# Start-up phase: tensor-engine warm-up products spread between the setup products, and the small bias-row loads moved to another DMA queue

A Trainium2 kernel in raw Bass, reviewed for correctness before it was run.

## The reference

~~~python
import numpy as np
import jax
import jax.numpy as jnp
def _softmax(x, axis=-1):
    return jax.nn.softmax(x, axis=axis)
def _gelu(x):
    return jax.nn.gelu(x, approximate=True)
def _silu(x):
    return jax.nn.silu(x)
def _sigmoid(x):
    return jax.nn.sigmoid(x)
def _layernorm(x, axis=-1, eps=1e-05):
    m = jnp.mean(x, axis=axis, keepdims=True)
    v = jnp.var(x, axis=axis, keepdims=True)
    return (x - m) / jnp.sqrt(v + eps)
def _scatter_add(tgt, idx, src, axis=0):
    return tgt.at[idx].add(src)
def _segment_sum(src, seg, n):
    return jax.ops.segment_sum(src, seg, n)
kernel_name = 'mk_adj_resnorm_d1_adj_r2_3b1262'
def setup_inputs(seed: int=0):
    np.random.seed(seed)
    _w = jnp.asarray
    def _rec_inputs():
        import jax
        import jax.numpy as jnp
        _gk = jax.random.key(seed)
        x = -0.0002928 + 1 * jax.random.normal(jax.random.fold_in(_gk, 1), (16, 512, 256), jnp.float32)
        _w = (1.0 + jnp.arange(512, dtype=jnp.float32)) ** (-0.5)
        _w = _w / _w.mean()
        _pij = jnp.clip(0.015625 * _w[:, None] * _w[None, :], 0.0, 1.0)
        _a = jax.random.uniform(jax.random.fold_in(_gk, 2), (16, 512, 512)) < _pij
        _a = jnp.logical_or(_a, jnp.swapaxes(_a, -1, -2))
        _a = jnp.logical_or(_a, jnp.eye(512, dtype=bool))
        _af = _a.astype(jnp.float32)
        _af = _af * jax.random.uniform(jax.random.fold_in(_gk, 3), (16, 512, 512), jnp.float32, 0.05, 1)
        adj = _af
        return (x, adj)
    x, adj = _rec_inputs()
    def _L0_gnn_setup():
        import jax, jax.numpy as jnp
        import numpy as np
        B, N, DIN, DOUT, K = (4, 1024, 256, 256, 3)
        key = jax.random.key(seed)
        ks = jax.random.split(key, 8)
        X = jax.random.normal(ks[0], (B, N, DIN), dtype=jnp.float32)
        A = jax.random.uniform(ks[1], (B, N, N), dtype=jnp.float32)
        Wv = jax.random.normal(ks[2], (DIN, DOUT), dtype=jnp.float32) * 0.02
        bv = jax.random.normal(ks[3], (DOUT,), dtype=jnp.float32) * 0.02
        aw = jax.random.normal(ks[4], (2 * DOUT, 1), dtype=jnp.float32) * 0.05
        ab = jax.random.normal(ks[5], (1,), dtype=jnp.float32) * 0.05
        Wk = jax.random.normal(ks[6], (K, DIN, DOUT), dtype=jnp.float32) * 0.02
        bk = jax.random.normal(ks[7], (K, DOUT), dtype=jnp.float32) * 0.02
        return {'X': X, 'A': A, 'Wv': Wv, 'bv': bv, 'aw': aw, 'ab': ab, 'Wk': Wk, 'bk': bk}
    _L0_gnn_all = _L0_gnn_setup()
    _L0_gnn_in = {k: v for k, v in _L0_gnn_all.items() if k in ('Wv', 'bv', 'aw', 'ab', 'Wk', 'bk')}
    del _L0_gnn_all
    return {'x': x, 'adj': adj, 'L0_gnn_Wv': _L0_gnn_in['Wv'], 'L0_gnn_bv': _L0_gnn_in['bv'], 'L0_gnn_aw': _L0_gnn_in['aw'], 'L0_gnn_ab': _L0_gnn_in['ab'], 'L0_gnn_Wk': _L0_gnn_in['Wk'], 'L0_gnn_bk': _L0_gnn_in['bk']}
def reference(x, adj, L0_gnn_Wv, L0_gnn_bv, L0_gnn_aw, L0_gnn_ab, L0_gnn_Wk, L0_gnn_bk):
    import jax
    import jax.numpy as jnp
    def _L0_gnn_ref(X, A, Wv, bv, aw, ab, Wk, bk):
        import jax, jax.numpy as jnp
        import numpy as np
        B, N, DIN, DOUT, K = (4, 1024, 256, 256, 3)
        d = Wv.shape[1]
        Xw = X @ Wv + bv
        sj = Xw @ aw[:d, 0]
        si = Xw @ aw[d:, 0]
        e = jax.nn.leaky_relu(sj[:, None, :] + si[:, :, None] + ab[0], negative_slope=0.2)
        alpha_matrix = A * jnp.exp(e)
        transition = alpha_matrix / (jnp.sum(alpha_matrix, axis=-1, keepdims=True) + 1e-12)
        H = jnp.zeros(X.shape[:-1] + (d,), dtype=X.dtype)
        Xk = X
        for k in range(Wk.shape[0]):
            H = H + Xk @ Wk[k] + bk[k]
            Xk = jnp.einsum('bij,bjd->bid', transition, Xk)
        return jax.nn.relu(H)
    x = _layernorm(x + _L0_gnn_ref(x, adj, L0_gnn_Wv, L0_gnn_bv, L0_gnn_aw, L0_gnn_ab, L0_gnn_Wk, L0_gnn_bk), axis=-1)
    return x
_drawn_inputs = setup_inputs
def setup_inputs(seed=0):
    import zlib
    import numpy as np
    out = dict(_drawn_inputs(seed))
    spreads = {}
    factors = {'L0_gnn_Wv': 4.355, 'L0_gnn_bv': 23.591, 'L0_gnn_aw': 4.428}
    for name, (base, spread) in spreads.items():
        noise = np.random.default_rng([zlib.crc32(name.encode()), seed]).standard_normal(out[name].shape)
        drawn = base * np.exp(spread * noise) if base else spread * noise
        out[name] = jnp.asarray(drawn.astype(out[name].dtype))
    for name, factor in factors.items():
        out[name] = (out[name] * factor).astype(out[name].dtype)
    return out
~~~

## The kernel before

This version passed the check below.

~~~python
from contextlib import ExitStack
import concourse.bass as bass
from concourse import mybir
ALU = mybir.AluOpType
ACT = mybir.ActivationFunctionType
F32 = mybir.dt.float32
F32R = mybir.dt.float32r
P = 128
ROWSUM_EPS = 1e-12
LN_EPS = 1e-5
PAR = 2
WARM_UP = 20
def build(nc, xT, adjT, x, WvT, a_bv, ab, Wk, bk, out):
    G, N, D = x.shape
    NB = N // P
    KB = D // P
    STEPS = Wk.shape[0]
    assert NB == 4 and KB == 2 and STEPS == 3 and G % 2 == 0
    WA = 2 * D
    WB = D + 2
    SJ, SI = D, D + 1
    U1 = D + 2
    PAIR = NB // 2
    HALF = N // 2
    xT_of = xT.rearrange("(q u) p k n -> q u p k n", u=PAR)
    adjT_of = adjT.rearrange("(q u) p b n -> q u p b n", u=PAR)
    x_of = x.rearrange("(q u) (p b) d -> q u p (b d)", u=PAR, b=NB)
    out_of = out.rearrange("(q u) (p b) d -> q u p (b d)", u=PAR, b=NB)
    def done(g4, n):
        return g4 + n
    with ExitStack() as ctx:
        def sb(name, shape, dt=F32):
            return ctx.enter_context(nc.sbuf_tensor(name, shape, dt))
        def ps(name, shape):
            return ctx.enter_context(nc.psum_tensor(name, shape, F32))
        def sem(name):
            return ctx.enter_context(nc.semaphore(name))
        w_raw = sb("w_raw", [P, KB, WA + WB])
        w_hi = sb("w_hi", [P, KB, WA + WB], F32R)
        w_lo = sb("w_lo", [P, KB, WA + WB], F32R)
        wvT = sb("wvT", [P, KB, D])
        a_bv_sb = sb("a_bv_sb", [P, KB, 3])
        bk_sb = sb("bk_sb", [STEPS, D])
        ab_sb = sb("ab_sb", [1, 1])
        ones = sb("ones", [P, P])
        bias_row = sb("bias_row", [P, WB])
        ident = sb("ident", [P, P])
        xT_in = [sb(f"xT_in{u}", [P, KB, N]) for u in range(PAR)]
        adj_in = [sb(f"adj_in{u}", [P, NB, N]) for u in range(PAR)]
        x_in = [sb(f"x_in{u}", [P, NB, D]) for u in range(PAR)]
        xT_hi = [sb(f"xT_hi{u}", [P, KB, N], F32R) for u in range(PAR)]
        xT_lo = [sb(f"xT_lo{u}", [P, KB, N], F32R) for u in range(PAR)]
        g0s = [sb(f"g0s{u}", [P, NB, WB]) for u in range(PAR)]
        g1 = [sb(f"g1_{u}", [P, NB, D]) for u in range(PAR)]
        factors = [sb(f"factors{u}", [P, NB, 2]) for u in range(PAR)]
        g2_hi = [sb(f"g2_hi{u}", [P, NB, U1], F32R) for u in range(PAR)]
        g2_lo = [sb(f"g2_lo{u}", [P, NB, U1], F32R) for u in range(PAR)]
        alpha = sb("alpha", [P, NB, N])
        al_hi = [sb(f"al_hi{u}", [P, NB, N], F32R) for u in range(PAR)]
        al_lo = [sb(f"al_lo{u}", [P, NB, N], F32R) for u in range(PAR)]
        denom = sb("denom", [P, NB])
        rcp = [sb(f"rcp{u}", [P, NB]) for u in range(PAR)]
        rcp_f = sb("rcp_f", [P, NB])
        v = [sb(f"v{u}", [P, NB, D]) for u in range(PAR)]
        v_hi = [sb(f"v_hi{u}", [P, NB, D], F32R) for u in range(PAR)]
        v_lo = [sb(f"v_lo{u}", [P, NB, D], F32R) for u in range(PAR)]
        h = sb("h", [P, NB, D])
        y = [sb(f"y{u}", [P, NB, D]) for u in range(PAR)]
        y_sum = sb("y_sum", [P, NB])
        warm = sb("warm", [P, 1])
        dev_sum = sb("dev_sum", [P, NB])
        minus_half = sb("minus_half", [P, PAIR])
        var_eps = sb("var_eps", [P, NB])
        minus_mean = sb("minus_mean", [P, NB])
        rstd = sb("rstd", [P, NB])
        shift = sb("shift", [P, NB])
        res = [sb(f"res{u}", [P, NB, D]) for u in range(PAR)]
        ps_a = ps("ps_a", [P, 2, WA])
        ps_b = ps("ps_b", [P, 512])
        ps_z = ps("ps_z", [P, N])
        ps_u = ps("ps_u", [P, NB, 512])
        w_loaded = sem("w_loaded")
        w12_loaded = sem("w12_loaded")
        v_loaded = sem("v_loaded")
        x0_loaded = sem("x0_loaded")
        rows_loaded = sem("rows_loaded")
        xT_loaded = [sem(f"xT_loaded{u}") for u in range(PAR)]
        adj_loaded = [sem(f"adj_loaded{u}") for u in range(PAR)]
        x_loaded = [sem(f"x_loaded{u}") for u in range(PAR)]
        stored = [sem(f"stored{u}") for u in range(PAR)]
        zeroed = sem("zeroed")
        ident_ready = sem("ident_ready")
        score_done = sem("score_done")
        bias_done = sem("bias_done")
        setup = sem("setup")
        w_hi_ready = sem("w_hi_ready")
        w_ready = sem("w_ready")
        xh_ready = sem("xh_ready")
        x_split = sem("x_split")
        wa_done = sem("wa_done")
        wb_done = sem("wb_done")
        g1_ready = sem("g1_ready")
        g2_ready = sem("g2_ready")
        g0s_ready = sem("g0s_ready")
        z_done = sem("z_done")
        factors_done = sem("factors_done")
        fh_ready = sem("fh_ready")
        f_ready = sem("f_ready")
        rcpf_done = sem("rcpf_done")
        exp_done = sem("exp_done")
        alpha_done = sem("alpha_done")
        alh_ready = sem("alh_ready")
        al_ready = sem("al_ready")
        t1_done = sem("t1_done")
        denom_done = sem("denom_done")
        rcp_done = sem("rcp_done")
        v_done = sem("v_done")
        vh_ready = sem("vh_ready")
        v_ready = sem("v_ready")
        t2_done = sem("t2_done")
        h_done = sem("h_done")
        y_done = sem("y_done")
        mean_done = sem("mean_done")
        dev_done = sem("dev_done")
        eps_done = sem("eps_done")
        rstd_done = sem("rstd_done")
        norm_ready = sem("norm_ready")
        res_ready = sem("res_ready")
        last_half = sem("last_half")
        block = ctx.enter_context(nc.Block())
        LOOPED = 4 * (G - 2)
        @block.sync
        def _(sp):
            def load_xT(q, u, first=False):
                if not first:
                    sp.wait_ge(x_split, done(8 * q + 4 * u, -4))
                sp.dma_start(xT_in[u][:, :, :], xT_of[q, u]).then_inc(xT_loaded[u], 16)
            def load_adj(q, u, first=False):
                if not first:
                    sp.wait_ge(alpha_done, done(8 * q + 4 * u, -4))
                sp.dma_start(adj_in[u][:, :, :], adjT_of[q, u]).then_inc(adj_loaded[u], 16)
            def load_x(q, u, first=False):
                if not first:
                    sp.wait_ge(y_done, done(8 * q + 4 * u, -4))
                sp.dma_start(x_in[u][:, :, :].rearrange("p b d -> p (b d)"), x_of[q, u]).then_inc(x_loaded[u], 16)
            sp.dma_start(wvT[:, :, :], WvT).then_inc(v_loaded, 16)
            sp.dma_start(w_raw[:, :, WA:WA + D], Wk[0].rearrange("(k p) n -> p k n", p=P)).then_inc(w_loaded, 16)
            for k in range(1, STEPS):
                sp.dma_start(w_raw[:, :, (k - 1) * D:k * D], Wk[k].rearrange("(k p) n -> p k n", p=P))\
                    .then_inc(w12_loaded, 16)
            load_xT(0, 1, first=True)
            load_adj(0, 0, first=True)
            load_adj(0, 1, first=True)
            for u in range(PAR):
                load_xT(1, u)
                load_adj(1, u)
                load_x(0, u, first=True)
            with sp.Fori(2, G // PAR, 1) as q:
                for u in range(PAR):
                    load_xT(q, u)
                    load_adj(q, u)
                    load_x(q - 1, u)
            for u in range(PAR):
                load_x(G // PAR - 1, u)
        @block.gpsimd
        def _(pool):
            nc.gpsimd.memset(ident[:, :], 0.0).then_inc(zeroed, 1)
            nc.gpsimd.memset(ones[:, :], 1.0)
            pool.wait_ge(zeroed, 1)
            nc.gpsimd.affine_select(out=ident[:, :], in_=ident[:, :], compare_op=ALU.not_equal, fill=1.0, base=0,
                                    pattern=[[-1, P]], channel_multiplier=1).then_inc(ident_ready, 1)
            nc.gpsimd.memset(minus_half[:, :], -0.5).then_inc(zeroed, 1)
            pool.wait_ge(zeroed, 2)
            for g4, u in ((4, 1), (8, 0)):
                pool.wait_ge(xh_ready, done(g4, 4))
                pool.wait_ge(x_split, g4)
                if g4 >= 8:
                    pool.wait_ge(wa_done, done(g4, -4))
                nc.gpsimd.tensor_tensor(xT_lo[u][:, :, :], xT_in[u][:, :, :], xT_hi[u][:, :, :].bitcast(F32),
                                        ALU.subtract).then_inc(x_split, 4)
            def mean(g4, half):
                rows = slice(2 * half, 2 * half + 2)
                pool.wait_ge(y_done, done(g4, 2 * half + 2))
                if half == 0 and (not isinstance(g4, int) or g4 > 0):
                    pool.wait_ge(norm_ready, g4)
                nc.gpsimd.tensor_scalar(minus_mean[:, rows], y_sum[:, rows], -1.0 / D, None, ALU.mult)\
                    .then_inc(mean_done, 2)
            def norm(g4, half):
                rows = slice(2 * half, 2 * half + 2)
                n = done(g4, 2 * half + 2)
                pool.wait_ge(dev_done, n)
                nc.gpsimd.tensor_scalar(var_eps[:, rows], dev_sum[:, rows], 1.0 / D, LN_EPS, ALU.mult, ALU.add)\
                    .then_inc(eps_done, 2)
                if half == 0 and (not isinstance(g4, int) or g4 > 0):
                    pool.wait_ge(res_ready, g4)
                pool.wait_ge(eps_done, n)
                nc.gpsimd.tensor_tensor(rstd[:, rows], var_eps[:, rows], minus_half[:, :], ALU.pow)\
                    .then_inc(rstd_done, 2)
                pool.wait_ge(mean_done, n)
                pool.wait_ge(rstd_done, n)
                nc.gpsimd.tensor_tensor(shift[:, rows], minus_mean[:, rows], rstd[:, rows], ALU.mult)\
                    .then_inc(norm_ready, 2)
            def both(g4):
                mean(g4, 0)
                mean(g4, 1)
                norm(g4, 0)
                norm(g4, 1)
            both(0)
            with pool.Fori(4, 4 * G, 4) as g4:
                both(g4)
        @block.tensor
        def _(pe):
            def products_a(g4, u, blocks):
                for b in blocks:
                    if b >= 2 or not isinstance(g4, int) or g4 >= 4:
                        pe.wait_ge(g2_ready, done(g4, b - 1))
                    rows = slice(b * P, (b + 1) * P)
                    for k in range(KB):
                        bank = ps_a[:, b % 2, :]
                        nc.tensor.matmul(bank, xT_hi[u][:, k, rows], w_hi[:, k, 0:WA], start=k == 0, stop=False)
                        nc.tensor.matmul(bank, xT_hi[u][:, k, rows], w_lo[:, k, 0:WA], start=False, stop=False)
                        last = nc.tensor.matmul(bank, xT_lo[u][:, k, rows], w_hi[:, k, 0:WA], start=False,
                                                stop=k == KB - 1)
                    last.then_inc(wa_done, 1)
            def products_b(g4, u, b, start=False):
                if isinstance(g4, int) and g4 == 0 and b % 2 == 0:
                    pe.wait_ge(x_split, done(g4, b + 2))
                elif b == 0:
                    pe.wait_ge(x_split, done(g4, 4))
                if not start:
                    pe.wait_ge(g0s_ready, done(g4, b))
                elif g4 > 0:
                    pe.wait_ge(g0s_ready, done(g4, b - 3))
                rows = slice(b * P, (b + 1) * P)
                bank = ps_u[:, b, 0:WB] if start else ps_b[:, 0:WB]
                for k in range(KB):
                    cols = slice(WA, WA + WB)
                    nc.tensor.matmul(bank, xT_hi[u][:, k, rows], w_hi[:, k, cols], start=k == 0, stop=False)
                    nc.tensor.matmul(bank, xT_hi[u][:, k, rows], w_lo[:, k, cols], start=False, stop=False)
                    last = nc.tensor.matmul(bank, xT_lo[u][:, k, rows], w_hi[:, k, cols], start=False,
                                            stop=k == KB - 1)
                last.then_inc(wb_done, 1)
            def spread_si(g4, u):
                pe.wait_ge(g0s_ready, done(g4, 4))
                if not isinstance(g4, int) or g4 > 0:
                    pe.wait_ge(exp_done, g4)
                for b in range(NB):
                    last = nc.tensor.transpose(ps_z[:, b * P:(b + 1) * P],
                                               g0s[u][:, b, SI:SI + 1].to_broadcast([P, P]), ident[:, :])
                last.then_inc(z_done, 4)
            def apply_1(g4, u, b, last=False, sources=range(NB)):
                if b == 0 and sources[0] == 0:
                    pe.wait_ge(f_ready, done(g4, 4))
                if sources[0] == 0:
                    if last:
                        pe.wait_ge(v_done, done(g4, b - 3))
                    elif not isinstance(g4, int) or g4 > 0:
                        pe.wait_ge(h_done, done(g4, b - 3))
                    else:
                        pe.wait_ge(g0s_ready, done(4, b + 1))
                cols = slice(b * P, (b + 1) * P)
                for j in sources:
                    if b == 0 and j % 2 == 0:
                        pe.wait_ge(al_ready, done(g4, j + 2))
                        pe.wait_ge(g2_ready, done(g4, j + 2))
                    nc.tensor.matmul(ps_u[:, b, 0:U1], al_hi[u][:, j, cols], g2_hi[u][:, j, :], start=j == 0,
                                     stop=False)
                    nc.tensor.matmul(ps_u[:, b, 0:U1], al_hi[u][:, j, cols], g2_lo[u][:, j, :], start=False,
                                     stop=False)
                    end = nc.tensor.matmul(ps_u[:, b, 0:U1], al_lo[u][:, j, cols], g2_hi[u][:, j, :], start=False,
                                           stop=j == NB - 1)
                if NB - 1 in sources:
                    end.then_inc(t1_done, 1)
            def apply_2(g4, u, b, sources=range(NB), bank=None):
                pe.wait_ge(v_ready, done(g4, max(sources) + 1))
                bank = ps_u[:, b, 0:D] if bank is None else bank
                cols = slice(b * P, (b + 1) * P)
                for j in sources:
                    nc.tensor.matmul(bank, al_hi[u][:, j, cols], v_hi[u][:, j, :], start=j == 0, stop=False)
                    nc.tensor.matmul(bank, al_hi[u][:, j, cols], v_lo[u][:, j, :], start=False, stop=False)
                    last = nc.tensor.matmul(bank, al_lo[u][:, j, cols], v_hi[u][:, j, :], start=False,
                                            stop=j == NB - 1)
                if NB - 1 in sources:
                    last.then_inc(t2_done, 1)
            ALL = range(NB)
            pe.wait_ge(ident_ready, 1)
            for _ in range(WARM_UP):
                nc.tensor.matmul(ps_z[:, 0:P], ident[:, :], ident[:, :], start=True, stop=True)
            pe.wait_ge(v_loaded, 32)
            for k in range(KB):
                for e in range(KB):
                    end = nc.tensor.matmul(ps_z[:, 2 * k:2 * k + 2], wvT[:, e, k * P:(k + 1) * P], a_bv_sb[:, e, 0:2],
                                           start=e == 0, stop=e == KB - 1)
            end.then_inc(score_done, 1)
            pe.wait_ge(rows_loaded, 32)
            nc.tensor.matmul(ps_b[:, 0:D], ones[0:STEPS, :], bk_sb[:, :], start=True, stop=True)
            for e in range(KB):
                for a in range(2):
                    nc.tensor.matmul(ps_b[:, D:D + 1], a_bv_sb[:, e, 2:3].to_broadcast([P, P]), a_bv_sb[:, e, a:a + 1],
                                     start=e == 0 and a == 0, stop=False)
            nc.tensor.matmul(ps_b[:, D:D + 1], ones[0:1, :], ab_sb[:, :], start=False, stop=True)\
                .then_inc(bias_done, 1)
            pe.wait_ge(w_ready, 1)
            for b in ALL:
                products_b(0, 0, b, start=True)
            pe.wait_ge(w_ready, 2)
            products_a(0, 0, [0])
            spread_si(0, 0)
            products_a(0, 0, [1])
            for b in ALL:
                products_b(4, 1, b, start=True)
            products_a(0, 0, ALL[2:])
            for b in ALL:
                apply_1(0, 0, b, sources=ALL[:2])
            spread_si(4, 1)
            products_a(4, 1, [0])
            for b in ALL:
                apply_1(0, 0, b, sources=ALL[2:])
            with pe.Fori(0, LOOPED, 8) as pair4:
                for u in range(PAR):
                    g4 = pair4 + 4 * u
                    products_a(g4 + 4, 1 - u, ALL[1:3])
                    products_b(g4 + 8, u, 0)
                    products_a(g4 + 4, 1 - u, ALL[3:])
                    apply_2(g4, u, 0)
                    for b in ALL[1:]:
                        apply_2(g4, u, b)
                        products_b(g4 + 8, u, b)
                    apply_1(g4 + 4, 1 - u, 0)
                    spread_si(g4 + 8, u)
                    apply_1(g4 + 4, 1 - u, 1)
                    apply_1(g4 + 4, 1 - u, 2)
                    products_a(g4 + 8, u, [0])
                    apply_1(g4 + 4, 1 - u, 3)
            products_a(LOOPED + 4, 1, ALL[1:])
            for b in ALL[:3]:
                apply_2(LOOPED, 0, b)
            for b in ALL:
                apply_1(LOOPED + 4, 1, b, last=b == 3)
            pe.wait_ge(g0s_ready, 4 * G)
            apply_2(LOOPED, 0, 3, bank=ps_b[:, 0:D])
            for sources in (ALL[:2], ALL[2:]):
                for b in ALL:
                    if sources[0] == 0:
                        pe.wait_ge(v_done, done(LOOPED + 4, b + 1))
                    apply_2(LOOPED + 4, 1, b, sources)
        @block.scalar
        def _(act):
            def split_x(g4, u, loads):
                act.wait_ge(xT_loaded[u], loads)
                if not isinstance(g4, int) or g4 >= 8:
                    act.wait_ge(wa_done, done(g4, -4))
                nc.scalar.activation(xT_hi[u][:, :, :], xT_in[u][:, :, :], ACT.Copy).then_inc(xh_ready, 4)
            def leave_a(g4, u, b):
                act.wait_ge(wa_done, done(g4, b + 1))
                if b == 0 and (not isinstance(g4, int) or g4 >= 8):
                    act.wait_ge(t1_done, done(g4, -4))
                    act.wait_ge(v_done, done(g4, -4))
                f = factors[u][:, b, 0:1]
                nc.scalar.activation(g2_hi[u][:, b, 0:D], ps_a[:, b % 2, D:WA], ACT.Copy, scale=f)
                nc.scalar.activation(g1[u][:, b, :], ps_a[:, b % 2, 0:D], ACT.Copy, scale=f).then_inc(g1_ready, 1)
            def factor(g4, u):
                act.wait_ge(g0s_ready, done(g4, 4))
                if not isinstance(g4, int) or g4 >= 8:
                    act.wait_ge(v_done, done(g4, -4))
                nc.scalar.activation(factors[u][:, :, :], g0s[u][:, :, D:WB], ACT.Exp, scale=0.25)\
                    .then_inc(factors_done, 4)
                act.wait_ge(factors_done, done(g4, 4))
                nc.scalar.activation(g2_hi[u][:, :, D:U1], factors[u][:, :, :], ACT.Copy).then_inc(fh_ready, 4)
            def exponential(g4, u, b):
                if b == 0:
                    act.wait_ge(z_done, done(g4, 4))
                    if not isinstance(g4, int) or g4 > 0:
                        act.wait_ge(al_ready, g4)
                nc.scalar.activation(alpha[:, b, :], ps_z[:, :], ACT.Exp, scale=-1.0, bias=g0s[u][:, b, SJ:SJ + 1])\
                    .then_inc(exp_done, 1)
            def alpha_high(g4, u, half):
                act.wait_ge(alpha_done, done(g4, 2 * half + 2))
                if half == 0 and (not isinstance(g4, int) or g4 >= 8):
                    act.wait_ge(t2_done, done(g4, -4))
                rows = slice(2 * half, 2 * half + 2)
                nc.scalar.activation(al_hi[u][:, rows, :], alpha[:, rows, :], ACT.Copy).then_inc(alh_ready, 2)
            def v_high(g4, u, half):
                act.wait_ge(v_done, done(g4, 2 * half + 2))
                if half == 0 and (not isinstance(g4, int) or g4 >= 8):
                    act.wait_ge(t2_done, done(g4, -4))
                rows = slice(2 * half, 2 * half + 2)
                nc.scalar.activation(v_hi[u][:, rows, :], v[u][:, rows, :], ACT.Copy).then_inc(vh_ready, 2)
            def deviations(g4, u, half, stores=0):
                act.wait_ge(mean_done, done(g4, 2 * half + 2))
                if half == 0 and (not isinstance(g4, int) or g4 >= 8):
                    act.wait_ge(stored[u], stores)
                for b in range(2 * half, 2 * half + 2):
                    nc.scalar.activation(res[u][:, b, :], y[u][:, b, :], ACT.Square, bias=minus_mean[:, b:b + 1],
                                         accum_out=dev_sum[:, b:b + 1]).then_inc(dev_done, 1)
            def normalise(g4, u, half):
                act.wait_ge(norm_ready, done(g4, 2 * half + 2))
                for b in range(2 * half, 2 * half + 2):
                    nc.scalar.activation(res[u][:, b, :], y[u][:, b, :], ACT.Identity, bias=shift[:, b:b + 1],
                                         scale=rstd[:, b:b + 1]).then_inc(res_ready, 1)
            def store(q, g4, u):
                act.wait_ge(res_ready, done(g4, 4))
                act.dma_start(out_of[q, u], res[u][:, :, :].rearrange("p b d -> p (b d)")).then_inc(stored[u], 16)
            act.dma_start(a_bv_sb[:, :, :], a_bv).then_inc(v_loaded, 16)
            act.dma_start(xT_in[0][:, :, 0:HALF], xT_of[0, 0][:, :, 0:HALF]).then_inc(x0_loaded, 16)
            act.dma_start(xT_in[0][:, :, HALF:N], xT_of[0, 0][:, :, HALF:N]).then_inc(xT_loaded[0], 16)
            act.dma_start(bk_sb[:, :], bk).then_inc(rows_loaded, 16)
            act.dma_start(ab_sb[:, :], ab.rearrange("(o n) -> o n", o=1)).then_inc(rows_loaded, 16)
            act.wait_ge(ident_ready, 1)
            nc.scalar.activation(warm[:, :], ident[:, 0:1], ACT.Exp)
            act.wait_ge(setup, 2)
            act.wait_ge(w_loaded, 16)
            nc.scalar.activation(w_hi[:, :, WA:], w_raw[:, :, WA:], ACT.Copy).then_inc(w_hi_ready, 1)
            for nodes, loaded in ((slice(0, HALF), x0_loaded), (slice(HALF, N), xT_loaded[0])):
                act.wait_ge(loaded, 16)
                nc.scalar.activation(xT_hi[0][:, :, nodes], xT_in[0][:, :, nodes], ACT.Copy).then_inc(xh_ready, 2)
            act.wait_ge(w12_loaded, 32)
            nc.scalar.activation(w_hi[:, :, 0:WA], w_raw[:, :, 0:WA], ACT.Copy).then_inc(w_hi_ready, 1)
            split_x(4, 1, 16)
            factor(0, 0)
            leave_a(0, 0, 0)
            exponential(0, 0, 0)
            exponential(0, 0, 1)
            leave_a(0, 0, 1)
            exponential(0, 0, 2)
            alpha_high(0, 0, 0)
            leave_a(0, 0, 2)
            exponential(0, 0, 3)
            leave_a(0, 0, 3)
            alpha_high(0, 0, 1)
            factor(4, 1)
            split_x(8, 0, 32)
            for b in range(NB):
                exponential(4, 1, b)
            def finish(q, g4, u):
                normalise(g4, u, 0)
                normalise(g4, u, 1)
                store(q, g4, u)
            def step(q, g4, u, first=False, prepare=True, split=True, xT_loads=0, stores=0):
                leave_a(g4 + 4, 1 - u, 0)
                v_high(g4, u, 0)
                leave_a(g4 + 4, 1 - u, 1)
                v_high(g4, u, 1)
                leave_a(g4 + 4, 1 - u, 2)
                leave_a(g4 + 4, 1 - u, 3)
                alpha_high(g4 + 4, 1 - u, 0)
                alpha_high(g4 + 4, 1 - u, 1)
                if not first:
                    deviations(g4 - 4, 1 - u, 1)
                    finish(q, g4 - 4, 1 - u)
                if prepare:
                    factor(g4 + 8, u)
                if split:
                    split_x(g4 + 12, 1 - u, xT_loads)
                if prepare:
                    for b in range(NB):
                        exponential(g4 + 8, u, b)
                deviations(g4, u, 0, stores)
            LAST = G // PAR - 1
            step(0, 0, 0, first=True, xT_loads=32)
            step(0, 4, 1, xT_loads=48)
            with act.Fori(1, LAST - 1, 1) as q:
                step(q - 1, 8 * q, 0, xT_loads=16 * q + 32, stores=16 * q)
                step(q, 8 * q + 4, 1, xT_loads=16 * q + 48, stores=16 * q)
            step(LAST - 2, LOOPED - 8, 0, xT_loads=16 * LAST + 16, stores=16 * (LAST - 1))
            step(LAST - 1, LOOPED - 4, 1, split=False, stores=16 * (LAST - 1))
            leave_a(LOOPED + 4, 1, 0)
            v_high(LOOPED, 0, 0)
            leave_a(LOOPED + 4, 1, 1)
            v_high(LOOPED, 0, 1)
            leave_a(LOOPED + 4, 1, 2)
            alpha_high(LOOPED + 4, 1, 0)
            leave_a(LOOPED + 4, 1, 3)
            alpha_high(LOOPED + 4, 1, 1)
            deviations(LOOPED - 4, 1, 1)
            finish(LAST - 1, LOOPED - 4, 1)
            v_high(LOOPED + 4, 1, 0)
            deviations(LOOPED, 0, 0, 16 * LAST)
            v_high(LOOPED + 4, 1, 1)
            deviations(LOOPED, 0, 1)
            finish(LAST, LOOPED, 0)
            deviations(LOOPED + 4, 1, 0, 16 * LAST)
            deviations(LOOPED + 4, 1, 1)
            for half in range(2):
                if half == 0:
                    normalise(LOOPED + 4, 1, 0)
                    act.wait_ge(res_ready, done(LOOPED + 4, 2))
                else:
                    act.wait_ge(last_half, PAIR)
                cols = slice(half * PAIR * D, (half + 1) * PAIR * D)
                act.dma_start(out_of[LAST, 1][:, cols], res[1][:, :, :].rearrange("p b d -> p (b d)")[:, cols])\
                    .then_inc(stored[1], 16)
            act.wait_ge(stored[0], 8 * G)
            act.wait_ge(stored[1], 8 * G + 16)
        @block.vector
        def _(dve):
            def split_x(g4, u):
                dve.wait_ge(xh_ready, done(g4, 4))
                nc.vector.tensor_tensor(xT_lo[u][:, :, :], xT_in[u][:, :, :], xT_hi[u][:, :, :].bitcast(F32),
                                        ALU.subtract).then_inc(x_split, 4)
            def leave_b(g4, u, b, start=False):
                dve.wait_ge(wb_done, done(g4, b + 1))
                if not isinstance(g4, int) or g4 >= 8:
                    dve.wait_ge(h_done, done(g4, b - 7))
                bank = ps_u[:, b, 0:WB] if start else ps_b[:, 0:WB]
                nc.vector.tensor_tensor(g0s[u][:, b, :], bank, bias_row[:, :], ALU.add)\
                    .then_inc(g0s_ready, 1)
            def g2_low(g4, u, b):
                dve.wait_ge(g1_ready, done(g4, b + 1))
                nc.vector.scalar_tensor_tensor(g2_lo[u][:, b, 0:D], ps_a[:, b % 2, D:WA], factors[u][:, b, 0:1],
                                               g2_hi[u][:, b, 0:D].bitcast(F32), ALU.mult, ALU.subtract)\
                    .then_inc(g2_ready, 1)
            def f_low(g4, u):
                dve.wait_ge(fh_ready, done(g4, 4))
                nc.vector.tensor_tensor(g2_lo[u][:, :, D:U1], factors[u][:, :, :],
                                        g2_hi[u][:, :, D:U1].bitcast(F32), ALU.subtract).then_inc(f_ready, 4)
            def times_adj(g4, u, half, loads=0):
                dve.wait_ge(exp_done, done(g4, 2 * half + 2))
                if half == 0:
                    dve.wait_ge(adj_loaded[u], loads)
                two = alpha[:, 2 * half:2 * half + 2, :]
                nc.vector.scalar_tensor_tensor(two, two, 1.0, adj_in[u][:, 2 * half:2 * half + 2, :], ALU.max,
                                               ALU.mult)\
                    .then_inc(alpha_done, 2)
            def alpha_low(g4, u, half):
                dve.wait_ge(alh_ready, done(g4, 2 * half + 2))
                rows = slice(2 * half, 2 * half + 2)
                nc.vector.tensor_tensor(al_lo[u][:, rows, :], alpha[:, rows, :], al_hi[u][:, rows, :].bitcast(F32),
                                        ALU.subtract).then_inc(al_ready, 2)
            def row_sums(g4, u, half):
                rows = slice(2 * half, 2 * half + 2)
                dve.wait_ge(t1_done, done(g4, 2 * half + 2))
                nc.vector.scalar_tensor_tensor(denom[:, rows], factors[u][:, rows, 1], ROWSUM_EPS, ps_u[:, rows, D],
                                               ALU.mult, ALU.add).then_inc(denom_done, 2)
            def invert(g4, u, half):
                rows = slice(2 * half, 2 * half + 2)
                dve.wait_ge(denom_done, done(g4, 2 * half + 2))
                nc.vector.reciprocal(rcp[u][:, rows], denom[:, rows]).then_inc(rcp_done, 2)
            def invert_f(g4, u, half):
                rows = slice(2 * half, 2 * half + 2)
                dve.wait_ge(rcp_done, done(g4, 2 * half + 2))
                nc.vector.tensor_tensor(rcp_f[:, rows], rcp[u][:, rows], factors[u][:, rows, 0], ALU.mult)\
                    .then_inc(rcpf_done, 2)
            def combine(g4, u, half):
                dve.wait_ge(rcpf_done, done(g4, 2 * half + 2))
                for b in range(2 * half, 2 * half + 2):
                    nc.vector.scalar_tensor_tensor(v[u][:, b, :], ps_u[:, b, 0:D], rcp_f[:, b:b + 1], g1[u][:, b, :],
                                                   ALU.mult, ALU.add).then_inc(v_done, 1)
            def v_low(g4, u, half):
                dve.wait_ge(vh_ready, done(g4, 2 * half + 2))
                rows = slice(2 * half, 2 * half + 2)
                nc.vector.tensor_tensor(v_lo[u][:, rows, :], v[u][:, rows, :], v_hi[u][:, rows, :].bitcast(F32),
                                        ALU.subtract).then_inc(v_ready, 2)
            def hidden(g4, u, b, bank=None):
                dve.wait_ge(t2_done, done(g4, b + 1))
                bank = ps_u[:, b, 0:D] if bank is None else bank
                nc.vector.scalar_tensor_tensor(h[:, b, :], bank, rcp[u][:, b:b + 1], g0s[u][:, b, 0:D],
                                               ALU.mult, ALU.add).then_inc(h_done, 1)
            def residual(g4, u, b, loads):
                dve.wait_ge(h_done, done(g4, b + 1))
                if b == 0:
                    dve.wait_ge(x_loaded[u], loads)
                    if not isinstance(g4, int) or g4 > 0:
                        dve.wait_ge(mean_done, g4)
                    if not isinstance(g4, int) or g4 >= 8:
                        dve.wait_ge(res_ready, done(g4, -4))
                nc.vector.scalar_tensor_tensor(y[u][:, b, :], h[:, b, :], 0.0, x_in[u][:, b, :], ALU.max, ALU.add,
                                               accum_out=y_sum[:, b:b + 1]).then_inc(y_done, 1)
            nc.vector.memset(bias_row[:, SI:SI + 1], 0.0)
            dve.wait_ge(score_done, 1)
            for a, scale in enumerate((0.8, -0.8)):
                nc.vector.tensor_scalar(w_raw[:, :, WA + D + a],
                                        ps_z[:, 0:2 * KB].rearrange("p (k a) -> p k a", a=2)[:, :, a], scale, None,
                                        ALU.mult).then_inc(setup, 1)
            dve.wait_ge(bias_done, 1)
            nc.vector.tensor_copy(bias_row[:, 0:D], ps_b[:, 0:D]).then_inc(setup, 1)
            nc.vector.tensor_scalar(bias_row[:, SJ:SJ + 1], ps_b[:, D:D + 1], 0.8, None, ALU.mult).then_inc(setup, 1)
            dve.wait_ge(w_hi_ready, 1)
            nc.vector.tensor_tensor(w_lo[:, :, WA:], w_raw[:, :, WA:], w_hi[:, :, WA:].bitcast(F32), ALU.subtract)\
                .then_inc(w_ready, 1)
            for half in range(2):
                nodes = slice(half * HALF, (half + 1) * HALF)
                dve.wait_ge(xh_ready, 2 * half + 2)
                nc.vector.tensor_tensor(xT_lo[0][:, :, nodes], xT_in[0][:, :, nodes], xT_hi[0][:, :, nodes].bitcast(F32),
                                        ALU.subtract).then_inc(x_split, 2)
            dve.wait_ge(setup, 4)
            leave_b(0, 0, 0, start=True)
            leave_b(0, 0, 1, start=True)
            dve.wait_ge(w_hi_ready, 2)
            nc.vector.tensor_tensor(w_lo[:, :, 0:WA], w_raw[:, :, 0:WA], w_hi[:, :, 0:WA].bitcast(F32), ALU.subtract)\
                .then_inc(w_ready, 1)
            leave_b(0, 0, 2, start=True)
            leave_b(0, 0, 3, start=True)
            f_low(0, 0)
            g2_low(0, 0, 0)
            times_adj(0, 0, 0, 16)
            g2_low(0, 0, 1)
            leave_b(4, 1, 0, start=True)
            leave_b(4, 1, 1, start=True)
            alpha_low(0, 0, 0)
            leave_b(4, 1, 2, start=True)
            leave_b(4, 1, 3, start=True)
            g2_low(0, 0, 2)
            times_adj(0, 0, 1)
            g2_low(0, 0, 3)
            alpha_low(0, 0, 1)
            dve.wait_ge(x_split, 12)
            row_sums(0, 0, 0)
            invert(0, 0, 0)
            invert_f(0, 0, 0)
            combine(0, 0, 0)
            times_adj(4, 1, 0, 16)
            def step(g4, u, prepare=True, split=True, x_loads=0, adj_loads=0):
                f_low(g4 + 4, 1 - u)
                g2_low(g4 + 4, 1 - u, 0)
                row_sums(g4, u, 1)
                invert(g4, u, 1)
                invert_f(g4, u, 1)
                combine(g4, u, 1)
                g2_low(g4 + 4, 1 - u, 1)
                v_low(g4, u, 0)
                v_low(g4, u, 1)
                g2_low(g4 + 4, 1 - u, 2)
                times_adj(g4 + 4, 1 - u, 1)
                g2_low(g4 + 4, 1 - u, 3)
                hidden(g4, u, 0)
                if prepare:
                    leave_b(g4 + 8, u, 0)
                alpha_low(g4 + 4, 1 - u, 0)
                hidden(g4, u, 1)
                if prepare:
                    leave_b(g4 + 8, u, 1)
                alpha_low(g4 + 4, 1 - u, 1)
                hidden(g4, u, 2)
                residual(g4, u, 0, x_loads)
                if prepare:
                    leave_b(g4 + 8, u, 2)
                residual(g4, u, 1, x_loads)
                hidden(g4, u, 3)
                residual(g4, u, 2, x_loads)
                if prepare:
                    leave_b(g4 + 8, u, 3)
                residual(g4, u, 3, x_loads)
                if split:
                    split_x(g4 + 12, 1 - u)
                if prepare:
                    times_adj(g4 + 8, u, 0, adj_loads)
                row_sums(g4 + 4, 1 - u, 0)
                invert(g4 + 4, 1 - u, 0)
                invert_f(g4 + 4, 1 - u, 0)
                combine(g4 + 4, 1 - u, 0)
            step(0, 0, x_loads=16, adj_loads=32)
            step(4, 1, x_loads=16, adj_loads=32)
            with dve.Fori(8, LOOPED - 8, 8) as pair4:
                for u in range(PAR):
                    step(pair4 + 4 * u, u, x_loads=2 * pair4 + 16, adj_loads=2 * pair4 + 32)
            step(LOOPED - 8, 0, x_loads=8 * G - 16, adj_loads=8 * G)
            step(LOOPED - 4, 1, split=False, x_loads=8 * G - 16, adj_loads=8 * G)
            f_low(LOOPED + 4, 1)
            g2_low(LOOPED + 4, 1, 0)
            row_sums(LOOPED, 0, 1)
            invert(LOOPED, 0, 1)
            invert_f(LOOPED, 0, 1)
            combine(LOOPED, 0, 1)
            g2_low(LOOPED + 4, 1, 1)
            v_low(LOOPED, 0, 0)
            v_low(LOOPED, 0, 1)
            g2_low(LOOPED + 4, 1, 2)
            times_adj(LOOPED + 4, 1, 1)
            alpha_low(LOOPED + 4, 1, 0)
            g2_low(LOOPED + 4, 1, 3)
            hidden(LOOPED, 0, 0)
            alpha_low(LOOPED + 4, 1, 1)
            hidden(LOOPED, 0, 1)
            residual(LOOPED, 0, 0, 8 * G)
            residual(LOOPED, 0, 1, 8 * G)
            hidden(LOOPED, 0, 2)
            residual(LOOPED, 0, 2, 8 * G)
            row_sums(LOOPED + 4, 1, 0)
            invert(LOOPED + 4, 1, 0)
            invert_f(LOOPED + 4, 1, 0)
            combine(LOOPED + 4, 1, 0)
            v_low(LOOPED + 4, 1, 0)
            row_sums(LOOPED + 4, 1, 1)
            invert(LOOPED + 4, 1, 1)
            invert_f(LOOPED + 4, 1, 1)
            combine(LOOPED + 4, 1, 1)
            hidden(LOOPED, 0, 3, bank=ps_b[:, 0:D])
            residual(LOOPED, 0, 3, 8 * G)
            v_low(LOOPED + 4, 1, 1)
            for b in range(NB):
                hidden(LOOPED + 4, 1, b)
                residual(LOOPED + 4, 1, b, 8 * G)
            dve.wait_ge(norm_ready, 4 * G)
            for b in range(PAIR, NB):
                nc.vector.tensor_scalar(res[1][:, b, :], y[1][:, b, :], rstd[:, b:b + 1], shift[:, b:b + 1],
                                        ALU.mult, ALU.add).then_inc(last_half, 1)
def kernel(x, adj, L0_gnn_Wv, L0_gnn_bv, L0_gnn_aw, L0_gnn_ab, L0_gnn_Wk, L0_gnn_bk):
    import numpy as np
    import concourse.bacc as bacc
    from concourse.bass_utils import run_bass_kernel_spmd
    x, adj = np.asarray(x), np.asarray(adj)
    G, N, D = x.shape
    NB, KB = N // P, D // P
    xT = np.ascontiguousarray(x.reshape(G, P, NB, KB, P).transpose(0, 4, 3, 2, 1)).reshape(G, P, KB, N)
    adjT = np.ascontiguousarray(adj.reshape(G, P, NB, P, NB).transpose(0, 3, 4, 2, 1)).reshape(G, P, NB, N)
    WvT = np.asarray(L0_gnn_Wv).T.reshape(KB, P, D).transpose(1, 0, 2)
    aw, bv = np.asarray(L0_gnn_aw).reshape(2, KB, P), np.asarray(L0_gnn_bv).reshape(1, KB, P)
    a_bv = np.concatenate([aw, bv]).transpose(2, 1, 0)
    arrays = {"xT": xT, "adjT": adjT, "x": x, "WvT": WvT, "a_bv": a_bv, "ab": L0_gnn_ab, "Wk": L0_gnn_Wk,
              "bk": L0_gnn_bk}
    arrays = {k: np.ascontiguousarray(a) for k, a in arrays.items()}
    nc = bacc.Bacc("TRN2", target_bir_lowering=False, num_devices=1)
    ins = [nc.dram_tensor(f"{k}_dram", a.shape, mybir.dt.from_np(a.dtype), kind="ExternalInput").ap()
           for k, a in arrays.items()]
    out = nc.dram_tensor("out_dram", x.shape, F32, kind="ExternalOutput").ap()
    build(nc, *ins, out)
    r = run_bass_kernel_spmd(nc, [{f"{k}_dram": a for k, a in arrays.items()}], core_ids=[0])
    return r.results[0]["out_dram"]
~~~

## The change

The tensor engine's warm-up products are split into three groups of 7, 3 and 6. The engine then stays busy while it waits for the weight, bias-row and split-weight data, instead of doing all 20 products up front and idling later. The warm-up target moves to columns 128 to 255 of `ps_z`, so the groups that follow the score products leave the scores in columns 0 to 3 intact. The loads of `bk` and `ab` go from the scalar queue to the sync queue, behind `Wk[0]` and ahead of `Wk[1]` and `Wk[2]`, which shortens the scalar engine's start-up sequence.

~~~diff
--- before.py
+++ after.py
@@ -8,9 +8,9 @@
 P = 128
 ROWSUM_EPS = 1e-12
 LN_EPS = 1e-5
 PAR = 2
-WARM_UP = 20
+WARM_UP = 7, 3, 6
 def build(nc, xT, adjT, x, WvT, a_bv, ab, Wk, bk, out):
     G, N, D = x.shape
     NB = N // P
     KB = D // P
@@ -21,8 +21,9 @@
     SJ, SI = D, D + 1
     U1 = D + 2
     PAIR = NB // 2
     HALF = N // 2
+    WARM_COLS = slice(P, 2 * P)
     xT_of = xT.rearrange("(q u) p k n -> q u p k n", u=PAR)
     adjT_of = adjT.rearrange("(q u) p b n -> q u p b n", u=PAR)
     x_of = x.rearrange("(q u) (p b) d -> q u p (b d)", u=PAR, b=NB)
     out_of = out.rearrange("(q u) (p b) d -> q u p (b d)", u=PAR, b=NB)
@@ -144,8 +145,10 @@
                     sp.wait_ge(y_done, done(8 * q + 4 * u, -4))
                 sp.dma_start(x_in[u][:, :, :].rearrange("p b d -> p (b d)"), x_of[q, u]).then_inc(x_loaded[u], 16)
             sp.dma_start(wvT[:, :, :], WvT).then_inc(v_loaded, 16)
             sp.dma_start(w_raw[:, :, WA:WA + D], Wk[0].rearrange("(k p) n -> p k n", p=P)).then_inc(w_loaded, 16)
+            sp.dma_start(bk_sb[:, :], bk).then_inc(rows_loaded, 16)
+            sp.dma_start(ab_sb[:, :], ab.rearrange("(o n) -> o n", o=1)).then_inc(rows_loaded, 16)
             for k in range(1, STEPS):
                 sp.dma_start(w_raw[:, :, (k - 1) * D:k * D], Wk[k].rearrange("(k p) n -> p k n", p=P))\
                     .then_inc(w12_loaded, 16)
             load_xT(0, 1, first=True)
@@ -282,25 +285,29 @@
                                             stop=j == NB - 1)
                 if NB - 1 in sources:
                     last.then_inc(t2_done, 1)
             ALL = range(NB)
+            def warm_up(products):
+                for _ in range(products):
+                    nc.tensor.matmul(ps_z[:, WARM_COLS], ident[:, :], ident[:, :], start=True, stop=True)
             pe.wait_ge(ident_ready, 1)
-            for _ in range(WARM_UP):
-                nc.tensor.matmul(ps_z[:, 0:P], ident[:, :], ident[:, :], start=True, stop=True)
+            warm_up(WARM_UP[0])
             pe.wait_ge(v_loaded, 32)
             for k in range(KB):
                 for e in range(KB):
                     end = nc.tensor.matmul(ps_z[:, 2 * k:2 * k + 2], wvT[:, e, k * P:(k + 1) * P], a_bv_sb[:, e, 0:2],
                                            start=e == 0, stop=e == KB - 1)
             end.then_inc(score_done, 1)
+            warm_up(WARM_UP[1])
             pe.wait_ge(rows_loaded, 32)
             nc.tensor.matmul(ps_b[:, 0:D], ones[0:STEPS, :], bk_sb[:, :], start=True, stop=True)
             for e in range(KB):
                 for a in range(2):
                     nc.tensor.matmul(ps_b[:, D:D + 1], a_bv_sb[:, e, 2:3].to_broadcast([P, P]), a_bv_sb[:, e, a:a + 1],
                                      start=e == 0 and a == 0, stop=False)
             nc.tensor.matmul(ps_b[:, D:D + 1], ones[0:1, :], ab_sb[:, :], start=False, stop=True)\
                 .then_inc(bias_done, 1)
+            warm_up(WARM_UP[2])
             pe.wait_ge(w_ready, 1)
             for b in ALL:
                 products_b(0, 0, b, start=True)
             pe.wait_ge(w_ready, 2)
@@ -403,10 +410,8 @@
                 act.dma_start(out_of[q, u], res[u][:, :, :].rearrange("p b d -> p (b d)")).then_inc(stored[u], 16)
             act.dma_start(a_bv_sb[:, :, :], a_bv).then_inc(v_loaded, 16)
             act.dma_start(xT_in[0][:, :, 0:HALF], xT_of[0, 0][:, :, 0:HALF]).then_inc(x0_loaded, 16)
             act.dma_start(xT_in[0][:, :, HALF:N], xT_of[0, 0][:, :, HALF:N]).then_inc(xT_loaded[0], 16)
-            act.dma_start(bk_sb[:, :], bk).then_inc(rows_loaded, 16)
-            act.dma_start(ab_sb[:, :], ab.rearrange("(o n) -> o n", o=1)).then_inc(rows_loaded, 16)
             act.wait_ge(ident_ready, 1)
             nc.scalar.activation(warm[:, :], ident[:, 0:1], ACT.Exp)
             act.wait_ge(setup, 2)
             act.wait_ge(w_loaded, 16)
~~~

## The check

The check is the build for the chip, then a run in the instruction-level simulator with its race detector on. The run must end, and the outputs must be finite and agree with the reference within bounds. The ways it can end:

A. it passes
B. a data race: two accesses to the same memory (SBUF, PSUM or DRAM) that nothing orders, a PSUM bank conflict among them
C. a semaphore race: a wait that different increments can meet, or an increment or clear that is not ordered with a wait and can change what the wait sees
D. deadlock or hang: instructions wait on each other for ever, whether the build finds the cycle, the simulator stops, or the run times out
E. NaN or inf turns up in an output or on the way
F. wrong values: finite, but they differ from the reference by more than the check allows
G. a read of memory that was never written or still holds another tile's data, or an access out of bounds
H. the build refuses the kernel: no space, an operand or instruction that the hardware rules do not allow, or a check of the builder such as low-precision accumulation
I. the chip stops the program with an error

## The review, before the run

Only the prologue changes, so the steady loops matter only where they inherit its state.

**`ps_z`, highest risk.** `ps_z = ps("ps_z", [P, N])` with N = 512 fp32 is 2 KiB per partition, exactly one PSUM bank. The prologue has these accesses:
- PE writes `ps_z[:, WARM_COLS]`, columns 128:256, seven times.
- PE writes the scores to columns 0:4, and the last product does `end.then_inc(score_done, 1)`.
- PE runs `warm_up(WARM_UP[1])`, three more writes to 128:256. No wait stands between the score products and these.
- DVE does `dve.wait_ge(score_done, 1)`, then two `tensor_scalar` reads of `ps_z[:, 0:2 * KB]`.
- PE runs `warm_up(WARM_UP[2])` after the bias products. PE has waited only on `rows_loaded`, which the DVE does not raise.

The columns are disjoint, so no score is overwritten. The bank and all four partition quadrants are the same. PE's first wait on anything that follows the DVE reads is `pe.wait_ge(w_ready, 1)`, after all nine of these products. The two reads are therefore unordered against nine writes to their bank.

The overlap is also real in time. DVE has only a one-column memset before its wait, so it wakes at `score_done`. A 128-column product takes at least 107 ns at the cold clock, so the group of three lasts 320 ns or more. A small DVE read from PSUM costs about 120 cycles, or 125 ns, and there are two.

The Trainium skill's page "PSUM — Partial Sum Buffer" says a TensorE write and a VectorE access to one bank and quadrant at once collide even at disjoint columns, and that a semaphore must guard by bank. Each warm-up product also has `start=True`, which clears the written bits of the whole bank. That leaves the data in place, and the scores are already complete.

The old version put every warm-up product before the score products. PE next touched `ps_z` in `spread_si(0, 0)`, behind `g0s_ready` 4, which follows the reads. The rest of the kernel keeps the same discipline: ACT and DVE take turns on `ps_a` through `g1_ready`, and `ps_b` is read only after `bias_done`.

**`ps_b`.** The third group writes `ps_z` while DVE reads `ps_b`, so those banks differ. Safe.

**Score values.** Columns 0:4 are no longer pre-written, but each score group begins with `start=e == 0` and covers its two columns. No unwritten read.

**`rows_loaded`.** Two DMAs of 16 each, now on the sync queue; PE waits for 32, the full total. No partial wait is made, so completion order does not matter. Safe.

**`bk_sb`, `ab_sb`.** Written once and read only after `rows_loaded` 32. The shapes are unchanged, and a plain load may be issued from either queue.

**`w_loaded`, `w12_loaded`, `v_loaded`.** Totals stay 16, 32 and 32. The new loads only sit between them in issue order.

**Deadlock.** The sync engine issues both loads before its first wait. No warm-up product has a wait, and the three groups raise no semaphore, so every later count is as before.

**Later use of `ps_z`.** `spread_si` overwrites the bank in PE order, after `w_ready` and `g0s_ready`, and `exponential` waits for `z_done`. Safe.

**Build.** `WARM_UP` is a tuple and is only indexed; `WARM_COLS` is a valid slice; operand shapes are 128 by 128 as before.

**Numerics.** No formula changes. The warm-up results are never read.

The place that deserves least trust is `warm_up(WARM_UP[1])`, straight after `score_done`. Disjoint columns guard bytes, not the bank. The remaining chance of a pass is that the detector compares only byte ranges.

A 0.21, B 0.74, C 0.01, D 0.01, E 0.005, F 0.01, G 0.005, H 0.005, I 0.005

Forecast: B.

## The result

The version failed with a data race.

~~~text
PsumBankConflict: PSUM bank conflict (core 0): DVE READ(ps_z) and the earlier PE WRITE(ps_z) both use PSUM bank 3, partitions 0-31, and nothing orders them: the earlier instruction is PE instruction #14 and engine DVE is only synchronized with PE instructions through #11. Two engines may not access one 2048-byte PSUM bank within the same 32-partition quadrant at the same time, reads included and whether or not their bytes overlap (here partitions 0-127 on PE and 0-127 on DVE): the bank is one single-ported RAM per partition and the hardware does not arbitrate. On trn2 the NEFF runs to completion and NRT reports TRAINIUM_NC_ERROR_TYPE_PSUM_COLLISION (NRT_EXEC_COMPLETED_WITH_ERR, code 1004), a colliding read can return corrupted data and a colliding Activation or DVE write is mostly dropped; measured for every pairing of a PE write, an Activation read or write and a DVE read or write in one block, clean across quadrants and across banks. Order the two with a semaphore wait, or put them on different banks. (neuron-cc's scheduler fences such pairs, in a pass concourse does not run; Tile serializes the accesses to each PSUM bank.)
Prior Instruction I-211 :  PE Matmult out=[dt.float32@ps_z_set+128:[[512, 128], [1, 128]]] in=[dt.float32@ident_set:[[128, 128], [1, 128]], dt.float32@ident_set:[[128, 128], [1, 128]]] start_tensor_calc=True stop_tensor_calc=True tile_size=(128, 128) tile_position=(0, 0) 
Current Instruction I-1438 : DVE TensorScalarPtr wait:S[score_done]>=1 out=[dt.float32@w_raw_set+768:[[1540, 128], [770, 2]]] in=[dt.float32@ps_z_set:[[512, 128], [2, 2]], 0.8] op0=AluOpType.mult reverse0=False op1=AluOpType.bypass reverse1=False apply_transpose=False is_tensor_scalar_addr=False is_scalar_tensor_tensor=False is_tensor_tensor_scan=False negate_second_output=False  update:S[setup]++1
~~~

## The repair

A later version passed the same check. Against the failing version:

~~~diff
--- before.py
+++ after.py
@@ -22,7 +22,6 @@
     U1 = D + 2
     PAIR = NB // 2
     HALF = N // 2
-    WARM_COLS = slice(P, 2 * P)
     xT_of = xT.rearrange("(q u) p k n -> q u p k n", u=PAR)
     adjT_of = adjT.rearrange("(q u) p b n -> q u p b n", u=PAR)
     x_of = x.rearrange("(q u) (p b) d -> q u p (b d)", u=PAR, b=NB)
@@ -288,7 +287,7 @@
             ALL = range(NB)
             def warm_up(products):
                 for _ in range(products):
-                    nc.tensor.matmul(ps_z[:, WARM_COLS], ident[:, :], ident[:, :], start=True, stop=True)
+                    nc.tensor.matmul(ps_a[:, 0, 0:P], ident[:, :], ident[:, :], start=True, stop=True)
             pe.wait_ge(ident_ready, 1)
             warm_up(WARM_UP[0])
             pe.wait_ge(v_loaded, 32)
~~~

## Which parts matter

Each of these was run through the same check:

- only the part of the repair at lines 291 to 291 (from `nc.tensor.matmul(ps_z[:, WARM_COLS], ident[:, :], ident[:, :], start=T`) of the failing version: passed the check

## Why

**The fault.** `ps_z` is `[P, N]` with N = 512 fp32, which is 2048 bytes per partition, one whole PSUM bank. The change leaves two users of that bank unordered.

PE order in the failing version:
1. `warm_up(WARM_UP[0])` issues 7 products into `ps_z[:, WARM_COLS]`.
2. Four score products write columns 0 to 3 (KB = 2, two passes each). The last one does `end.then_inc(score_done, 1)`.
3. `warm_up(WARM_UP[1])` issues 3 more products into columns 128 to 255, with no wait in between.
4. After `pe.wait_ge(rows_loaded, 32)` come the bias products into `ps_b`, then `warm_up(WARM_UP[2])` with 6 more products into `ps_z`.

DVE does `dve.wait_ge(score_done, 1)` and then reads `ps_z[:, 0:2 * KB]` twice. `score_done` orders it behind the score products and nothing later. PE waits for no result of those reads until `pe.wait_ge(w_ready, 1)`, which stands after both groups.

**The message.** Counting products gives 7 + 4 = 11, so #11 is the last score product, and 11 + 3 = 14 is the last product of the second group. That fits "only synchronized with PE instructions through #11" and "PE instruction #14". The PE output is `ps_z_set+128`, the warm-up columns. The DVE instruction writes `w_raw_set+768`, where WA + D = 512 + 256, with factor 0.8, so it is the first of the two reads. The columns do not overlap. The conflict is over bank 3 in the same quadrants.

In the version before, all 20 products preceded the score products, so `score_done` covered them. PE's next write to `ps_z` was in `spread_si(0, 0)`, behind the DVE work that raises `g0s_ready`.

**The repair.** The line that counts sends the products to `ps_a[:, 0, 0:P]`. The run of parts shows that this line alone passes. Removing `WARM_COLS` only deletes a name that is no longer used.

It is a cure, because no other engine touches that bank during the warm-up:
- ACT first reads `ps_a` in `leave_a(0, 0, 0)`, after `wa_done`.
- `wa_done` is raised by `products_a(0, 0, [0])`, which follows all three groups on PE.
- DVE first reads it in `g2_low`, after `g1_ready`, which follows that ACT read.
- `products_a` begins with `start=k == 0`, so it does not add to what the warm-up left there.

The first group needed no move, since it precedes the score products on PE; it moved because all groups share one function. The DMA moves, the 7/3/6 split and the tuple stay in the passing version. The DMA moves and the tuple have no part in the fault; the split is what put products behind `score_done`, and it does no harm once they write another bank.

**Not settled.** The message names only a product of the second group. By the code the third group is just as unordered with the DVE reads, but moving only one of the two groups was not run. A PE wait for `setup` to reach 2 before the second group would also order the pair, at the cost of idle time; not run. The message shows a missing order. It does not show whether the read and a write fell in the same cycles.

## On a chip

Yes, whenever the accesses overlap: the Trainium skill's page "PSUM — Partial Sum Buffer" measures a TensorE write against a VectorE read in one bank and quadrant as `PSUM_COLLISION` with status 1004, disjoint columns included, and says colliding reads mostly return wrong data. Here the wrong data would be the attention-score columns of `w_raw`. No chip run of this kernel is shown, so how often the two would overlap is open.

## The review in hindsight

The review was right on the letter and the place. Two steps decided it. It computed that `ps_z` is "exactly one PSUM bank". It then looked for the first PE wait that depends on the DVE reads and found `pe.wait_ge(w_ready, 1)`, "after all nine of these products". It also saw that the new column slice protects bytes only. The place it trusted least, `warm_up(WARM_UP[1])`, is the group that the message names.

One step goes further than its support: "The overlap is also real in time." The durations come from general formulas and one assumed clock state, and the message gives no times. The missing order was enough for the verdict.

The 0.21 for a pass rested on a detector that compares byte ranges. The tool text states the opposite rule: "whether or not their bytes overlap".

## What to carry to other kernels

When filler or warm-up products move from before a semaphore increment to after it, that increment no longer orders them for the engine that waits on it. Find the next wait by which the writing engine learns that the reader is done, and treat every write between the increment and that wait as unordered with the read. Judge PSUM by bank and 32-partition quadrant: disjoint columns of one bank do not separate two engines. For the scratch target of such products, check that no other engine touches its bank until a semaphore raised after them, that no accumulation group is open in that bank, and that the columns hold no value still needed.
